# A change to a kernel

A Trainium2 kernel in raw Bass. Each change is traced through the code before it is run; then its result is given, and at the end why.

## The inputs

From the reference program:

~~~python
kernel_name = 'mk_metaformer_d1_conv_nhwc256_8ee2c2'
~~~

The reference program's inputs, by name, type and shape:

~~~text
x: float32 [4, 48, 48, 256]
L0_conv_sin: float32 [48, 48, 32]
L0_conv_cos: float32 [48, 48, 32]
L0_conv_mask: float32 [8, 2304, 2304]
L0_conv_Wq: float32 [256, 256]
L0_conv_bq: float32 [256]
L0_conv_Wk: float32 [256, 256]
L0_conv_bk: float32 [256]
L0_conv_Wv: float32 [256, 256]
L0_conv_bv: float32 [256]
L0_conv_dw_w: float32 [5, 5, 1, 256]
L0_conv_dw_b: float32 [256]
L0_conv_Wo: float32 [256, 256]
L0_conv_bo: float32 [256]
L0_ffn_W_gat: float32 [256, 16]
L0_ffn_att_src: float32 [4, 4]
L0_ffn_att_dst: float32 [4, 4]
L0_ffn_b_gat: float32 [16]
L0_ffn_ln_gamma: float32 [16]
L0_ffn_ln_beta: float32 [16]
L0_ffn_W1: float32 [4, 256, 512]
L0_ffn_b1: float32 [4, 512]
L0_ffn_W2: float32 [4, 512, 256]
L0_ffn_b2: float32 [4, 256]
L0_ffn_edge_index: int32 [2, 1048576]
~~~

## The kernel

This version passes the check below. Parts that the changes do not touch are left out, as marked.

~~~python
from contextlib import ExitStack
import numpy as np
import concourse.bass as bass
from concourse import mybir
F32 = mybir.dt.float32
F16 = mybir.dt.float16
BF16 = mybir.dt.bfloat16
I32 = mybir.dt.int32
I16 = mybir.dt.int16
U32 = mybir.dt.uint32
ALU = mybir.AluOpType
ACT = mybir.ActivationFunctionType
AX = mybir.AxisListType
REDUCE_MAX = bass.bass_isa.ReduceOp.max
B, H, W, C = 4, 48, 48, 256
NH, HD = 8, 32
N = H * W
M = B * N
P = 128
CC = C // P
TG = 3
GT = TG * P
GI = N // GT
# ... lines 24 to 32 stand in the diff
TR = HF + GHD
E = 1048576
EC = E // P
ET = 16
LO, HI = 6, 1536
NTILE = M // P
FC = GF // P
FG = 2
FT = FG * P
NFG = M // FT
# ... lines 43 to 49 left out
HALF = EC // 2
# ... lines 51 to 54 left out
class Steps:
    def __init__(self, eng, sem, start=0):
        self.eng, self.sem, self.start, self.n = eng, sem, start, 0
# ... lines 58 to 61 left out
    def mark(self, ins):
        self.n += 1
        ins.then_inc(self.sem, 1)
    def wait(self):
        self.eng.wait_ge(self.sem, self.start + self.n)
class Space:
    def __init__(self, nc, ctx, tag):
        self.nc, self.ctx, self.tag = nc, ctx, tag
    def sb(self, name, shape, dt=F32):
        return self.ctx.enter_context(self.nc.sbuf_tensor(f"{self.tag}_{name}", shape, dt))
    def ps(self, name, shape, dt=F32):
        return self.ctx.enter_context(self.nc.psum_tensor(f"{self.tag}_{name}", shape, dt))
    def sem(self, name):
        return self.ctx.enter_context(self.nc.semaphore(f"{self.tag}_{name}"))
def make_identity(pool, ident, sem):
    pool.memset(ident[:, :], 0.0).then_inc(sem, 1)
# ... lines 78 to 80 left out
def part_wait(eng, passed):
    eng.sem_inc(passed, 1)
def layernorm_stats(dve, step, x_tiles, stats, mean_var, tiles, passed):
    for t in range(tiles):
        step.mark(dve.bn_stats(stats[:, t, :], x_tiles[:, t, :]))
    step.wait()
    part_wait(dve, passed)
    for t in range(tiles):
        step.mark(dve.bn_aggr(mean_var[:, t, :], stats[:, t, :]))
    step.wait()
def reciprocal_root(dve, step, root, var, tmp, eps):
    step(dve.reciprocal(root[:, :], root[:, :]))
    step(dve.tensor_tensor(tmp[:, :], root[:, :], root[:, :], ALU.mult))
    step(dve.scalar_tensor_tensor(out=tmp[:, :], in0=var, scalar=eps, in1=tmp[:, :], op0=ALU.add, op1=ALU.mult))
    step(dve.tensor_scalar(tmp[:, :], tmp[:, :], -0.5, 1.5, ALU.mult, ALU.add))
# ... lines 96 to 101 stand in the diff
        x_in = [s.sb(f"x_in{i}", [P, TG, C]) for i in range(2)]
        x_norm = [s.sb(f"x_norm{i}", [P, TG, C]) for i in range(2)]
        stats = s.sb("stats", [P, TG, 6])
        mean_var = s.sb("mean_var", [P, TG, 2])
        rstd = s.sb("rstd", [P, TG])
        newton = s.sb("newton", [P, TG])
        ident = s.sb("ident", [P, P])
        xT = [s.sb(f"xT{i}", [P, CC, GT]) for i in range(2)]
        w = [s.sb(f"w{i}", [P, CC, C]) for i in range(5)]
        bias = s.sb("bias", [P, 5, CC])
        bv_row = s.sb("bv_row", [P, C])
        cos = s.sb("cos", [P, N])
        sin = s.sb("sin", [P, N])
# ... lines 115 to 119 left out
        hi = [[s.sb(f"hi{i}{j}", [P, CC, GT], F16) for j in range(2)] for i in range(2)]
        lo = [[s.sb(f"lo{i}{j}", [P, CC, GT], F16) for j in range(2)] for i in range(2)]
# ... lines 122 to 145 left out
        stored = [s.sem(f"stored{i}") for i in range(2)]
        zeroed = s.sem("zeroed")
        dve_s = s.sem("dve_s")
        passed = s.sem("passed")
# ... lines 150 to 157 left out
        def _(sp):
            for i, n in enumerate(["Wq", "Wq_swap", "Wk", "Wk_swap", "Wv"]):
                sp.dma_start(w[i][:, :, :], a[n].rearrange("(k p) n -> p k n", p=P)).then_inc(const_in, 16)
            for i, n in enumerate(["bq", "bq_swap", "bk", "bk_swap", "bv"]):
                sp.dma_start(bias[:, i, :], a[n]).then_inc(const_in, 16)
            sp.dma_start(bv_row[:, :], a["bv_row"].to_broadcast([P, C])).then_inc(const_in, 16)
            sp.dma_start(sign[:, :], a["sign"]).then_inc(const_in, 16)
            for r in range(P // HD):
                sp.dma_start(cos[r * HD:(r + 1) * HD, :], a["cos"]).then_inc(const_in, 16)
                sp.dma_start(sin[r * HD:(r + 1) * HD, :], a["sin"]).then_inc(const_in, 16)
            sp.wait_ge(zeroed, 1)
            pad = scr["v_pad"].rearrange("(m p) b n -> b p m n", p=P)
            for b in range(B):
                for row in (0, H + 2):
                    sp.dma_start(pad[b][:, :, row * W:(row + 2) * W],
                                 zeros[:, None, :].to_broadcast([P, CC, 2 * W])).then_inc(zeroed, 16)
            for g in range(NG):
# ... lines 175 to 178 left out
                sp.dma_start(pad[b][:, :, (gi * GR + 2) * W:(gi * GR + 2) * W + GT], v_chan[par][:, :, :])\
                    .then_inc(stored[par], 16)
                sp.dma_start(scr["v_rows"].rearrange("(g t p) c -> g p t c", t=TG, p=P)[g], v_tok[par][:, :, :])\
                    .then_inc(stored[par], 16)
                for i, name in enumerate(["q_parts", "k_parts"]):
                    dst = scr[name].rearrange("h s n -> (h s) n")[0:2 * C].rearrange("(s m p) n -> s p m n", m=CC, p=P)
                    sp.wait_ge(parts_ok, 2 * g + i + 1)
                    for sl, part in enumerate((hi, lo)):
                        sp.dma_start(dst[sl][:, :, tok:tok + GT], part[i][par][:, :, :]).then_inc(stored[par], 16)
            for par in range(2):
                sp.wait_ge(stored[par], 16 * STORES * NG // 2)
            sp.wait_ge(zeroed, 1 + 16 * 2 * B)
# ... lines 191 to 237 left out
        def _(act):
            def root(g):
                act.wait_ge(stats_ok, g + 1)
                act.activation(rstd[:, :], mean_var[:, :, 1], ACT.Sqrt, bias=eps[:, :]).then_inc(root_ok, 1)
            def take_turned(g):
                act.wait_ge(turn_done, g + 1)
                for m in range(CC):
                    act.activation(xT[g % 2][:, m, :], t_ps[:, m, :GT], ACT.Identity).then_inc(xT_ok, 1)
            act.sem_inc(lin_taken, LINS)
# ... lines 247 to 251 left out
            act.mul(bias[:, 2:4, :], bias[:, 2:4, :], HD ** -0.5).then_inc(act_const, 1)
            act.wait_ge(act_const, 1)
            for g in range(NG):
                par = g % 2
                for n in range(LINS):
# ... lines 257 to 262 left out
                    act.activation(lin[:, wi, m, :], o_ps[:, n % 4, :GT], ACT.Identity, bias=bias[:, wi, m:m + 1],
                                   scale=1.0 if wi < 2 else HD ** -0.5).then_inc(lin_taken, 1)
                if g + 2 < NG:
                    root(g + 2)
                if g >= 2:
                    act.wait_ge(stored[par], 16 * STORES * (g // 2))
                for m in range(CC):
                    act.wait_ge(lin_done, ALL * g + LINS + m + 1)
                    act.activation(v_chan[par][:, m, :], o_ps[:, 4 + m, :GT], ACT.Identity,
                                   bias=bias[:, 4, m:m + 1]).then_inc(chan_taken, 1)
                for n in range(2):
                    act.wait_ge(turned_ok, 2 * g + n + 1)
                    act.activation(hi[n][par][:, :, :], turned[n][:, :, :], ACT.Identity).then_inc(hi_ok, 1)
        @block.vector
        def _(dve):
# ... lines 278 to 280 left out
            def statistics(g):
                dve.wait_ge(x_ready[g % 2], 16 * (g // 2) + 16)
                layernorm_stats(dve, step, x_in[g % 2], stats, mean_var, TG, passed)
                dve.sem_inc(stats_ok, 1)
            def normalise(g):
# ... lines 286 to 294 left out
                dve.sem_inc(x_free, 1)
            def rotate(g, n):
                here = slice(g % GI * GT, (g % GI + 1) * GT)
# ... lines 298 to 304 left out
                dve.tensor_tensor(turned[n][:, :, :], turned[n][:, :, :], tmp[:, :, :],
                                  ALU.add).then_inc(turned_ok, 1)
                dve.wait_ge(turned_ok, 2 * g + n + 1)
                dve.sem_inc(lin_free, 1)
# ... lines 309 to 315 left out
            for g in range(NG):
# ... lines 317 to 323 left out
                if g >= 2:
                    dve.wait_ge(stored[par], 16 * STORES * (g // 2))
                dve.wait_ge(lin_done, ALL * g + ALL - 1)
                dve.tensor_tensor(v_tok[par][:, 0:2, :], o_ps[:, 4, :].rearrange("p (t c) -> p t c", t=2),
                                  bv_row[:, None, :].to_broadcast([P, 2, C]), ALU.add).then_inc(rows_taken, 1)
                dve.wait_ge(lin_done, ALL * g + ALL)
                dve.tensor_tensor(v_tok[par][:, 2, :], o_ps[:, 5, 0:C], bv_row[:, :], ALU.add).then_inc(rows_taken, 1)
                for n in range(2):
                    dve.wait_ge(hi_ok, 2 * g + n + 1)
                    dve.tensor_tensor(lo[n][par][:, :, :], turned[n][:, :, :], hi[n][par][:, :, :],
                                      ALU.subtract).then_inc(parts_ok, 1)
def attend(nc, a, scr):
    WHOLE = (4, 10, 16)
    UC = 9
    KC = N // 3
    EXP_LAG, TURN_LAG, AV_LAG = 4, 15, 4
    SPI = B * UC
    JPU, JPI = JM, B * JM
    ITER = NH * GI
    T_RING, PART_RING = 3, 9
    ctx = ExitStack()
    with ctx:
# ... lines 346 to 369 stand in the diff
        v_in = [s.sem(f"v_in{b}") for b in range(B)]
        mask_in = [s.sem(f"mask_in{t}") for t in range(TG)]
        score_done = s.sem("score_done")
        score_taken = s.sem("score_taken")
        max_ok = s.sem("max_ok")
        exp_ok = s.sem("exp_ok")
        turn_done = s.sem("turn_done")
        hi_ok = s.sem("hi_ok")
        lo_ok = s.sem("lo_ok")
        v_scaled = s.sem("v_scaled")
        v_hi_ok = s.sem("v_hi_ok")
# ... lines 381 to 388 stand in the diff
        def wait_chunk(eng, it, j):
            if j % JPU in WHOLE:
                eng.wait_ge(hi_ok, it * JPI + j + 1)
            else:
                eng.wait_ge(lo_ok, it * splits(JPI) + splits(j + 1))
        block = ctx.enter_context(nc.Block())
        q_scr, k_scr = (scr[n].rearrange("h s n -> (h s) n")[0:2 * C].rearrange("(s c) n -> s c n", c=C)
                        for n in ("q_parts", "k_parts"))
        def loads(sp, h, g, new_head, first):
            it = h * GI + g
            for b in range(B):
                if b == 3:
                    for t in range(TG):
                        if not first:
                            sp.wait_ge(score_taken, 2 + SPI * it - UC + 3 * t + 3)
                        sp.dma_start(mask[t][:, :], a["mask"].rearrange("h (g t p) m -> h g t p m", t=TG, p=P)[h, g, t])\
                            .then_inc(mask_in[t], 16)
                if not first:
                    sp.wait_ge(score_done, SPI * it - SPI + UC * b + UC)
                for r in range(2):
                    sp.dma_start(q_sb[b][2 * HD * r:2 * HD * (r + 1), :],
                                 q_scr[r:r + 1, bass.ds(h * HD, HD), bass.ds(g * GT + b * N, GT)]
                                 .to_broadcast([2, HD, GT])).then_inc(q_in[b], 16)
                if new_head:
                    for r in range(2):
                        sp.dma_start(k_sb[b][2 * HD * r:2 * HD * (r + 1), :],
                                     k_scr[:, bass.ds(h * HD, HD), b * N:(b + 1) * N]).then_inc(k_in[b], 16)
        def load_v(sp, h):
            for b in range(B):
                if not (isinstance(h, int) and h == 0):
                    sp.wait_ge(v_ok[b], h)
                    part_wait(sp, passed)
# ... lines 421 to 424 left out
        def head(sp, h):
            loads(sp, h, 0, True, isinstance(h, int) and h == 0)
            if isinstance(h, int) and h == 0:
# ... lines 428 to 430 left out
            if not (isinstance(h, int) and h == NH - 1):
                load_v(sp, h + 1)
            with sp.Fori(V_AT, GI) as g:
                loads(sp, h, g, False, False)
        @block.sync
        def _(sp):
            head(sp, 0)
            with sp.Fori(1, NH - 1) as h:
                head(sp, h)
            head(sp, NH - 1)
        @block.gpsimd
# ... lines 442 to 458 stand in the diff
                pool.tensor_scalar(v_rows[b][:, :, :], v_rows[b][:, :, :], V_SCALE, None, ALU.mult).then_inc(v_scaled, 1)
                pool.wait_ge(v_scaled, h * B + b + 1)
                part_wait(pool, passed)
                pool.tensor_copy(v_sb[b][:, :, 0:HD], v_rows[b][:, :, :]).then_inc(v_hi_ok, 1)
                for i, j in enumerate(WHOLE):
# ... lines 464 to 473 stand in the diff
                    for b in range(B):
                        unit(h, g, b)
                for b in range(B):
                    unit(h, GI - 1, b)
                    parts_of_v(h + 1, b)
            with pool.Fori(0, GI) as g:
# ... lines 480 to 501 stand in the diff
            for k in ks:
                b, c = k // UC, k % UC
                if not (static and it >= ITER):
                    t, part = c // 3, c % 3
                    if c == 0:
                        pe.wait_ge(q_in[b], it * 32 + 32)
                        pe.wait_ge(k_in[b], h * 32 + 32)
                    pe.wait_ge(score_taken, it * SPI + k + 1)
                    for c0, n in ((0, 512), (512, KC - 512)):
                        last = pe.matmul(score_ps[k % 2][:, c0:c0 + n], q_sb[b][:, t * P:(t + 1) * P],
                                         k_sb[b][:, part * KC + c0:part * KC + c0 + n], start=True, stop=True)
                    last.then_inc(score_done, 1)
                for jj in range(2):
                    j = 2 * (k - TURN_LAG) + jj
                    if not (static and not 0 <= it * JPI + j < ITER * JPI):
                        tb, tj = j // JPU % B, j % JPU
                        if tj == 0:
                            pe.wait_ge(exp_ok, it * SPI + (j // JPU) * UC + UC)
                        if not (static and it * JPI + j < T_RING):
                            wait_chunk(pe, it, j - T_RING)
# ... lines 522 to 530 left out
        DRAIN = range(0, TURN_LAG + (AV_LAG + 1) // 2)
        @block.tensor
        def _(pe):
            pe.sem_inc(turn_done, JPI)
            pe.sem_inc(av_done, PART_RING)
            pe.wait_ge(ident_ok, 2)
            pe_steps(pe, 0, 0, True, 0, range(SPI))
            with pe.Fori(1, GI) as g:
                pe_steps(pe, 0, g, False, g, range(SPI))
            with pe.Fori(1, NH) as h:
                pe_steps(pe, h, 0, True, h * GI, range(SPI))
                with pe.Fori(1, GI) as g:
                    pe_steps(pe, h, g, False, h * GI + g, range(SPI))
            pe_steps(pe, NH, 0, True, ITER, DRAIN)
        def act_steps(act, it, ks):
            static = isinstance(it, int)
            for k in ks:
                e = k - EXP_LAG
                if not (static and not 0 <= it * SPI + e < ITER * SPI):
                    b, c = e // UC % B, e % UC
                    t, part = c // 3, c % 3
# ... lines 552 to 558 stand in the diff
                        tj = j % JPU
# ... lines 560 to 573 stand in the diff
            with act.Fori(1, ITER) as it:
                act_steps(act, it, range(SPI))
            act_steps(act, ITER, DRAIN)
        def dve_steps(dve, it, ks):
            static = isinstance(it, int)
            for k in ks:
                b, c = k // UC, k % UC
                if not (static and it >= ITER):
                    t, part = c // 3, c % 3
                    if b == 0 and part == 0:
                        dve.wait_ge(mask_in[t], it * 16 + 16)
                    dve.wait_ge(score_done, it * SPI + k + 1)
                    dve.wait_ge(turn_done, it * JPI + b * JPU + (part + 1) * JPU // 3)
# ... lines 587 to 620 stand in the diff
    def columns(q):
        off = q % 5 - 2
        here = slice(max(0, -off), W - max(0, off))
        return here, slice(here.start + off, here.stop + off)
# ... lines 625 to 632 stand in the diff
        yT = [s.sb(f"yT{i}", [P, CC, GT]) for i in range(2)]
        x2 = [s.sb(f"x2{i}", [P, TG, C]) for i in range(2)]
        x_norm = s.sb("x_norm", [P, TG, C])
        tT = [s.sb(f"tT{i}", [P, CC, GT]) for i in range(2)]
        node = [s.sb(f"node{i}", [P, TG, HF + 2 * GHD]) for i in range(2)]
        prod = s.sb("prod", [P, 2, TG, HF])
        stats = s.sb("stats", [P, TG, 6])
# ... lines 640 to 643 left out
        ident = s.sb("ident", [P, P])
        diag = s.sb("diag", [P, CC, NP, P])
        taps = s.sb("taps", [P, CC, TAPS])
        dw_b = s.sb("dw_b", [P, CC])
        wo = s.sb("wo", [P, CC, C])
        bo_row = s.sb("bo_row", [P, C])
        w_gat = s.sb("w_gat", [P, CC, HF])
        att_rows = s.sb("att_rows", [P, 2, HF])
        conv_ps = [s.ps(f"conv{m}", [P, 512]) for m in range(CC)]
        o_ps = s.ps("o_ps", [P, 4, C])
        t_ps = s.ps("t_ps", [P, CC, 512])
        h_ps = s.ps("h_ps", [P, TG, HF])
        ident_ok = s.sem("ident_ok")
        const_in = s.sem("const_in")
# ... lines 658 to 665 stand in the diff
        conv_done = s.sem("conv_done")
        yT_ok = s.sem("yT_ok")
        o_done = s.sem("o_done")
        x2_ok = s.sem("x2_ok")
        stats_ok = s.sem("stats_ok")
        root_ok = s.sem("root_ok")
        norm_ok = s.sem("norm_ok")
        turn_done = s.sem("turn_done")
        tT_ok = s.sem("tT_ok")
        h_done = s.sem("h_done")
        node_ok = s.sem("node_ok")
        stored = [s.sem(f"stored{i}") for i in range(2)]
        dve_s = s.sem("dve_s")
        passed = s.sem("passed")
        NCONST = 8
        x_v = a["x"].rearrange("(g t p) c -> g p t c", t=TG, p=P)
# ... lines 682 to 687 stand in the diff
            sp.dma_start(taps[:, :, :], a["dw_w"]).then_inc(const_in, 16)
            sp.dma_start(dw_b[:, :], a["dw_b"]).then_inc(const_in, 16)
            sp.dma_start(wo[:, :, :], a["Wo"].rearrange("(k p) n -> p k n", p=P)).then_inc(const_in, 16)
            sp.dma_start(bo_row[:, :], a["bo_row"].to_broadcast([P, C])).then_inc(const_in, 16)
            sp.dma_start(w_gat[:, :, :], a["W_gat"].rearrange("(k p) n -> p k n", p=P)).then_inc(const_in, 16)
# ... lines 693 to 711 stand in the diff
            with sp.Fori(0, B) as b:
                with sp.Fori(0, GI // 2) as gp:
                    for par in range(2):
                        sp.wait_ge(in_free, b * GI + gp * 2 + par + 1)
                        load(b, gp * 2 + par, b * GI + gp * 2 + par, par)
            sp.wait_ge(in_free, NG + 1)
            load(0, 0, 0, 0)
        @block.gpsimd
        def _(pool):
            make_identity(pool, ident, ident_ok)
            pool.wait_ge(const_in, 16 * NCONST)
            with pool.Fori(0, NG // 2) as i:
                for par in range(2):
# ... lines 725 to 728 left out
                    pool.tensor_tensor(x_res[par][:, :, :], x_res[par][:, :, :],
                                       bo_row[:, None, :].to_broadcast([P, TG, C]), ALU.add).then_inc(x_res_ok, 1)
# ... lines 731 to 738 left out
        def _(act):
            def turn(g, par):
                act.wait_ge(turn_done, g + 1)
                for m in range(CC):
                    act.activation(tT[par][:, m, :], t_ps[:, m, :GT], ACT.Identity).then_inc(tT_ok, 1)
                act.wait_ge(tT_ok, 2 * g + 2)
                act.dma_start(tT_v[:, :, bass.ds(g * GT, GT)], tT[par][:, :, :]).then_inc(stored[par], 16)
            def store_nodes(g, par):
                act.wait_ge(node_ok, g + 1)
                act.dma_start(node_v[g], node[par][:, :, :]).then_inc(stored[par], 16)
            def one(g, i, par, first):
# ... lines 750 to 752 left out
                act.dma_start(x2_v[g], x2[par][:, :, :]).then_inc(stored[par], 16)
                act.wait_ge(stats_ok, g + 1)
                act.activation(rstd[:, :], mean_var[:, :, 1], ACT.Sqrt, bias=eps[:, :]).then_inc(root_ok, 1)
                if not first:
                    store_nodes(g - 1, 1 - par)
            def close():
                turn(NG - 1, 1)
                store_nodes(NG - 1, 1)
            pairs(act, one, close)
            for par in range(2):
                act.wait_ge(stored[par], 48 * NG // 2)
# ... lines 764 to 777 stand in the diff
                for t in range(TG):
                    for m in range(CC):
                        last = pe.transpose(t_ps[:, m, t * P:(t + 1) * P], x_norm[:, t, m * P:(m + 1) * P], ident[:, :])
                last.then_inc(turn_done, 1)
                pe.wait_ge(tT_ok, 2 * g + 2)
                for t in range(TG):
# ... lines 784 to 787 left out
            def one(g, i, par, first):
                pe.wait_ge(yT_ok, 2 * g + 2)
                if not first:
                    pe.wait_ge(x2_ok, g)
                for t in range(TG):
                    for k in range(CC):
                        last = pe.matmul(o_ps[:, t, :], yT[par][:, k, t * P:(t + 1) * P], wo[:, k, :],
# ... lines 795 to 799 left out
            pe.wait_ge(const_ok, 1)
            pe.wait_ge(const_in, 16 * NCONST)
            conv(0, 0, 0)
            pairs(pe, one, lambda: turn(NG - 1, 1))
        @block.vector
        def _(dve):
# ... lines 806 to 814 stand in the diff
                for n, q in enumerate(PE_TAPS):
                    last = dve.tensor_scalar(diag[:, m, n, :], ident[:, :], taps[:, m, q:q + 1], None, ALU.mult)
            last.then_inc(const_ok, 1)
            def add_taps(par, taps_of):
                for q in taps_of:
                    for m in range(CC):
                        view = win[par][:, m, :].rearrange("p (r w) -> p r w", w=W)
                        here, there = columns(q)
                        sums = acc[:, m, :].rearrange("p (r w) -> p r w", w=W)
                        step(dve.scalar_tensor_tensor(out=sums[:, :, here], in0=view[:, q // 5:q // 5 + GR, there],
                                                      scalar=taps[:, m, q:q + 1], in1=sums[:, :, here],
# ... lines 826 to 842 stand in the diff
                dve.wait_ge(h_done, g + 1)
                dve.tensor_copy(node[par][:, :, 0:HF], h_ps[:, :, :])
                for k in range(2):
                    step(dve.tensor_tensor(prod[:, k, :, :], h_ps[:, :, :],
                                           att_rows[:, k, None, :].to_broadcast([P, TG, HF]), ALU.mult))
                for k in range(2):
                    last = dve.tensor_reduce(node[par][:, :, HF + k * GHD:HF + (k + 1) * GHD],
                                             prod[:, k, :, :].rearrange("p t (h x) -> p t h x", x=NX), AX.X, ALU.add)
                last.then_inc(node_ok, 1)
            begin_mix(0, 0)
            end_mix(0, 0)
            MIX = step.n
            FEATURES = 2
            PER = (MIX - 1) + 2 * TG + 5 + FEATURES
            def one(g, i, par, first):
                step.start, step.n = MIX + g * PER - (0 if first else FEATURES), 0
                begin_mix(i + par, 1 - par)
                dve.wait_ge(o_done, g + 1)
                dve.wait_ge(x_res_ok, g + 1)
                if not (isinstance(i, int) and i == 0):
                    dve.wait_ge(stored[par], 48 * i)
                dve.tensor_tensor(x2[par][:, :, :], o_ps[:, 0:TG, :], x_res[par][:, :, :], ALU.add).then_inc(x2_ok, 1)
                dve.wait_ge(x2_ok, g + 1)
                dve.sem_inc(x_free, 1)
                layernorm_stats(dve, step, x2[par], stats, mean_var, TG, passed)
                dve.sem_inc(stats_ok, 1)
# ... lines 869 to 884 left out
def combine(nc, scr, out):
# ... lines 886 to 901 left out
    for name, shape in (("last_keys", (P, LAST_COLS)),):
        scr[name] = nc.dram_tensor(f"scr_{name}", shape, I32, kind="Internal").ap()
    ctx = ExitStack()
    with ctx:
# ... lines 906 to 909 left out
        kind, way, moves = (move_space[:, i * EC:(i + 1) * EC] for i in range(3))
# ... lines 911 to 917 left out
        def carve(space, at, *dims):
            size = int(np.prod(dims))
            names = " ".join(f"d{k}" for k in range(len(dims)))
            view = space[:, at:at + size]
            if len(dims) > 1:
                view = view.rearrange(f"p ({names}) -> p {names}", **{f"d{k}": d for k, d in enumerate(dims)})
# ... lines 924 to 930 left out
        for i in range(B_RING):
            view, at = carve(halves, at, HI)
            one_hi.append(view)
        for i in range(L_RING):
            view, at = carve(halves, at, ET, P)
            at_p.append(view)
            view, at = carve(halves, at, ET, NTILE)
# ... lines 938 to 941 left out
        for i in range(RING):
            view, at = carve(floats, at, NX, FG, C)
            y_all.append(view)
            view, at = carve(floats, at, FG, C)
# ... lines 946 to 948 left out
        for i in range(2):
            view, at = carve(words, at, NTILE, HF)
            work.append(view)
        sums, at = carve(words, at, NTILE, TR)
# ... lines 953 to 974 left out
        lo = s.sb("lo", [P, ET])
        hi = s.sb("hi", [P, ET])
# ... lines 977 to 982 left out
        part = [s.sb(f"part{i}", [P, ET, TR], F16) for i in range(3)]
# ... lines 984 to 996 left out
        ident = s.sb("ident", [P, P])
# ... lines 998 to 1005 left out
        acc = s.ps("acc", [P, 3, 512])
# ... lines 1007 to 1009 left out
        turn_ps = [acc[:, n, :] for n in range(3)]
# ... lines 1011 to 1023 left out
        passed = s.sem("passed")
# ... lines 1025 to 1045 left out
        evac_ok = s.sem("evac_ok")
# ... lines 1047 to 1090 left out
        def _(sp):
            sp.dma_start(nodes[:, :, :], scr["nodes"].rearrange("(t p) f -> p t f", p=P)).then_inc(const_in, 16)
            for dst, n in ((b_gat, "b_gat"), (gamma, "ln_gamma"), (beta, "ln_beta")):
                sp.dma_start(dst[:, :], a[n].to_broadcast([P, HF])).then_inc(const_in, 16)
            sp.dma_start(eps[:, :], a["ln_eps"].to_broadcast([P, 1])).then_inc(const_in, 16)
# ... lines 1096 to 1100 left out
            def load_group(g, slot):
                sp.wait_ge(h_done, NX * 2 * (g + 1))
                sp.dma_start(tT[slot][:, :, :],
                             scr["tT"].rearrange("(m p) n -> p m n", p=P)[:, :, bass.ds(g * FT, FT)]).then_inc(t_in[slot], 16)
# ... lines 1105 to 1112 left out
            for x in range(NX):
                sp.dma_start(w2[:, x, :, :], a["W2"][x].rearrange("(k p) c -> p k c", p=P)).then_inc(weights_in, 16)
                sp.dma_start(b2_row[:, x, :], a["b2"][x:x + 1, :].to_broadcast([P, C])).then_inc(weights_in, 16)
            for i in range(2):
                sp.sem_inc(y_stored[i], 16)
# ... lines 1118 to 1142 left out
            for g in range(G_PACK + G_EDGE, NFG):
# ... lines 1144 to 1147 left out
                if g == NFG - 2:
                    sp.wait_ge(evac_ok, 1)
# ... lines 1150 to 1156 left out
        def _(pool):
# ... lines 1158 to 1175 left out
            def body(c, slot):
                for par in range(2):
                    pool.wait_ge(decoded, 2 * c + par + 1)
                    pool.wait_ge(weight_ok, 2 * c + par + 1)
                    part_wait(pool, passed)
# ... lines 1181 to 1189 left out
        def _(act):
            act.wait_ge(exp_in, 1)
            act.sem_inc(gelu_ok, 2)
            act.activation(loops[:, :, HF:], work[0][:, :, 0:GHD], ACT.Exp)
            act.activation(last_val[:, :, HF:], work[1][:, :, 0:GHD], ACT.Exp).then_inc(exp_out, 1)
# ... lines 1195 to 1198 left out
            def gelu(g, e):
                act.wait_ge(y_done, 1 + g * NX + e)
                for h in range(2):
                    act.wait_ge(h_done, 2 * NX * 2 + (g * NX + e) * 2 + h + 1)
                    for c in range(2):
                        last = act.activation(hidden[e % 2][:, 2 * h + c, :], h_ps[:, h, c, :], ACT.Gelu,
                                              bias=b1[:, e, 2 * h + c:2 * h + c + 1])
# ... lines 1206 to 1210 left out
            def body(c, slot):
                for par in range(2):
                    act.wait_ge(logit_ok, 2 * c + par + 1)
                    act.activation(val[:, :, HF:], logit[:, :, :], ACT.Exp).then_inc(exp_out, 1)
# ... lines 1215 to 1230 left out
            act.activation(small[2][:, :], small[1][:, :], ACT.Sqrt, bias=eps[:, :]).then_inc(root_out, 1)
# ... lines 1232 to 1234 left out
            act.activation(gates[:, :, :], score[:, :, :], ACT.Exp).then_inc(root_out, 1)
# ... lines 1236 to 1241 left out
        def _(pe):
            pe.sem_inc(h_done, 2 * NX * 2)
            pe.sem_inc(y_done, 2)
# ... lines 1245 to 1309 left out
            for n in range(3):
                pe.matmul(acc[:AROWS, n, :], zeros[:, 0:AROWS], zeros[:, :], start=False, stop=True,
                          skip_group_check=True)
            pe.matmul(times_ps[:, 0:NTILE], zeros[:, 0:P], zeros[:, 0:NTILE], start=False, stop=True,
                      skip_group_check=True).then_inc(acc_done, 1)
# ... lines 1315 to 1318 left out
            pe.wait_ge(evac_ok, 1)
# ... lines 1320 to 1334 left out
        def _(dve):
            step = Steps(dve, dve_s)
            def take_output(g, e):
                dve.wait_ge(y_stored[e % 2], 16 + 16 * (g * (NX // 2) + e // 2))
                dve.wait_ge(y_done, 2 + g * NX + e + 1)
                dve.tensor_tensor(y[e % 2][:, :, :], y_ps[e % 2][:, :, :],
                                  b2_row[:, e, None, :].to_broadcast([P, FG, C]), ALU.add).then_inc(y_taken, 1)
# ... lines 1342 to 1352 left out
            dve.tensor_reduce(peak[:, :], src_logit.rearrange("p t h -> p h t"), AX.X, ALU.max).then_inc(peak_ok, 1)
# ... lines 1354 to 1364 left out
            dve.sem_inc(table_ok, 1)
# ... lines 1366 to 1369 left out
            dve.sem_inc(exp_in, 1)
# ... lines 1371 to 1375 left out
            dve.sem_inc(limit_ok, 1)
            dve.wait_ge(weights_in, 16 * NWEIGHTS)
            dve.sem_inc(y_taken, 2)
# ... lines 1379 to 1382 left out
            dve.sem_inc(wide_ok, 1)
# ... lines 1384 to 1390 left out
            dve.sem_inc(weight_ok, 2)
# ... lines 1392 to 1432 left out
            def process(n, i, par, parts, dt, g):
# ... lines 1434 to 1449 left out
                whole = val
                for k in range(parts - 1):
# ... lines 1452 to 1455 left out
                    whole = rest
# ... lines 1457 to 1503 left out
            def shift(rows, d, half):
                end = min(HALF * (half + 1), EC - d)
                here, there = slice(HALF * half, end), slice(HALF * half + d, end + d)
# ... lines 1507 to 1665 left out
def metaformer(nc, a, out):
# ... lines 1667 to 1675 left out
    scr = {n: nc.dram_tensor(f"scr_{n}", shape, dt, kind="Internal").ap() for n, (shape, dt) in shapes.items()}
# ... lines 1677 to 1694 left out
~~~

## The check

Each version is built for the chip and then run in the instruction-level simulator with its race detector on. The run must end, and the outputs must be finite and agree with the reference within bounds. A version can fail by a data race, a semaphore race, a deadlock, NaN or inf, wrong values, a read of memory that it has not written, or a refusal by the build. The simulator fills memory that was never written with NaN and refuses most reads of bytes that still belong to an earlier tile.

## Change 1, to the kernel above

~~~diff
--- before.py
+++ after.py
@@ -24,9 +24,9 @@
 NG = M // GT
 GR = GT // W
 PH, PW = H + 4, W + 4
-VS = 3 * HD
+VS = 2 * HD + 1
 V_SCALE = 64.0
-P_SHIFT = 14 * float(np.log(2.0))
+P_SCALE = float(1 << 14)
 JM = N // P
 NX, GF, GHD = 4, 512, 4
 HF = GHD * NX
@@ -96,6 +96,7 @@
     step(dve.tensor_tensor(root[:, :], root[:, :], tmp[:, :], ALU.mult))
 def project_and_pack(nc, a, scr):
     scr["v_rows"] = nc.dram_tensor("scr_v_rows", (M, C), F32, kind="Internal").ap()
+    scr["att_rows"] = nc.dram_tensor("scr_att_rows", (M, C), F32, kind="Internal").ap()
     ctx = ExitStack()
     with ctx:
         s = Space(nc, ctx, "qkv")
@@ -346,24 +347,25 @@
         s = Space(nc, ctx, "att")
         q_sb = [s.sb(f"q{b}", [P, GT], F16) for b in range(B)]
         k_sb = [s.sb(f"k{b}", [P, N], F16) for b in range(B)]
-        v_sb = [s.sb(f"v{b}", [P, JM, VS], F16) for b in range(B)]
+        v_sb = [s.sb(f"v{b}", [P, JM, VS + 1], F16) for b in range(B)]
         mask = [s.sb(f"mask{t}", [P, N]) for t in range(TG)]
         prob = [s.sb(f"prob{b}", [P, TG, N]) for b in range(B)]
         row_max = [s.sb(f"row_max{i}", [P, TG, 3]) for i in range(2)]
         neg_max = [s.sb(f"neg_max{i}", [P, TG]) for i in range(2)]
-        shift = s.sb("shift", [P, 3])
-        junk = s.sb("junk", [P, 3])
         pair = [s.sb(f"pair{i}", [P, 2 * GT], F16) for i in range(PART_RING)]
         hi = [p[:, 0:GT] for p in pair]
         lo = [p[:, GT:] for p in pair]
         whole = [p[:, :].bitcast(F32) for p in pair]
         v_rows = [s.sb(f"v_rows{b}", [P, JM, HD]) for b in range(B)]
-        v_whole = [s.sb(f"v_whole{b}", [P, len(WHOLE), VS]) for b in range(B)]
-        out_sb = [s.sb(f"out{i}", [VS, GT]) for i in range(2)]
+        v_whole = [s.sb(f"v_whole{b}", [P, len(WHOLE), HD + 1]) for b in range(B)]
+        out_sb = [s.sb(f"out{i}", [P, TG, VS]) for i in range(2)]
+        out_sum = s.sb("out_sum", [P, TG, HD])
+        att_sb = [s.sb(f"att{i}", [P, TG, HD]) for i in range(2)]
         ident = s.sb("ident", [P, P])
         score_ps = [s.ps(f"score{i}", [P, 1024]) for i in range(2)]
         turn_ps = [s.ps(f"turn{i}", [P, 512]) for i in range(T_RING)]
-        out_ps = s.ps("out_ps", [P, 512])
+        out_bank = s.ps("out_ps", [P, 512])
+        out_ps = [out_bank[:, i * 256:i * 256 + TG * VS].rearrange("p (t v) -> p t v", v=VS) for i in range(2)]
         ident_ok = s.sem("ident_ok")
         q_in = [s.sem(f"q_in{b}") for b in range(B)]
         k_in = [s.sem(f"k_in{b}") for b in range(B)]
@@ -381,8 +383,9 @@
         v_ok = [s.sem(f"v_ok{b}") for b in range(B)]
         av_done = s.sem("av_done")
         evac_ok = s.sem("evac_ok")
+        joined = s.sem("joined")
+        att_ok = s.sem("att_ok")
         stored = [s.sem(f"stored{i}") for i in range(2)]
-        shift_ok = s.sem("shift_ok")
         passed = s.sem("passed")
         def splits(j):
             return j // JPU * (JPU - len(WHOLE)) + sum(1 for k in range(j % JPU) if k not in WHOLE)
@@ -442,17 +445,25 @@
         def _(pool):
             make_identity(pool, ident, ident_ok)
             for b in range(B):
-                pool.memset(v_whole[b][:, :, HD:2 * HD], 0.0)
-                pool.memset(v_whole[b][:, :, 2 * HD:], 1.0)
+                pool.memset(v_whole[b][:, :, HD:], V_SCALE)
+                pool.memset(v_sb[b][:, :, HD:HD + 1], V_SCALE)
+            att_v = scr["att_rows"].rearrange("(b g t p) (h d) -> b g h p t d", b=B, t=TG, p=P, d=HD)
             def unit(h, g, b):
                 u = (h * GI + g) * B + b
                 pool.wait_ge(evac_ok, u + 1)
-                dst = scr["att"].rearrange("k (h d) n -> h k d n", d=HD)
-                for k in range(2):
-                    pool.dma_start(dst[h, k, :, bass.ds(g * GT + b * N, GT)],
-                                   out_sb[b % 2][k * HD:(k + 1) * HD, :]).then_inc(stored[b % 2], 16)
-                pool.dma_start(scr["att_sum"][bass.ds(h, 1), bass.ds(g * GT + b * N, GT)],
-                               out_sb[b % 2][2 * HD:2 * HD + 1, :]).then_inc(stored[b % 2], 16)
+                part_wait(pool, passed)
+                pool.tensor_tensor(out_sum[:, :, :], out_sb[b % 2][:, :, 0:HD], out_sb[b % 2][:, :, HD + 1:], ALU.add)\
+                    .then_inc(joined, 1)
+                pool.wait_ge(stored[b % 2], 16 * ((h * GI + g) * (B // 2) + b // 2))
+                part_wait(pool, passed)
+                pool.wait_ge(joined, u + 1)
+                part_wait(pool, passed)
+                pool.tensor_tensor(att_sb[b % 2][:, :, :], out_sum[:, :, :],
+                                   out_sb[b % 2][:, :, HD:HD + 1].to_broadcast([P, TG, HD]), ALU.divide)\
+                    .then_inc(att_ok, 1)
+                pool.wait_ge(att_ok, u + 1)
+                part_wait(pool, passed)
+                pool.dma_start(att_v[b, g, h], att_sb[b % 2][:, :, :]).then_inc(stored[b % 2], 16)
             def parts_of_v(h, b):
                 pool.wait_ge(v_in[b], h * 16 + 16)
                 part_wait(pool, passed)
@@ -464,10 +475,9 @@
                     pool.tensor_copy(v_whole[b][:, i, 0:HD], v_rows[b][:, j, :])
                 pool.wait_ge(v_hi_ok, h * B + b + 1)
                 part_wait(pool, passed)
-                pool.tensor_tensor(v_sb[b][:, :, HD:2 * HD], v_rows[b][:, :, :], v_sb[b][:, :, 0:HD], ALU.subtract)\
+                pool.tensor_tensor(v_sb[b][:, :, HD + 1:VS], v_rows[b][:, :, :], v_sb[b][:, :, 0:HD], ALU.subtract)\
                     .then_inc(v_ok[b], 1)
             for b in range(B):
-                pool.memset(v_sb[b][:, :, 2 * HD:], 1.0)
                 parts_of_v(0, b)
             with pool.Fori(0, NH - 1) as h:
                 with pool.Fori(0, GI - 1) as g:
@@ -480,22 +490,26 @@
                 for b in range(B):
                     unit(NH - 1, g, b)
             for i in range(2):
-                pool.wait_ge(stored[i], 48 * ITER * B // 2)
+                pool.wait_ge(stored[i], 16 * ITER * B // 2)
         def multiply(pe, h, new_head, it, j):
             ab, aj = j // JPU % B, j % JPU
             if aj == 0:
                 if not (new_head and j < 0 and isinstance(h, int) and h == 0):
                     pe.wait_ge(v_ok[ab], h + (0 if new_head and j < 0 else 1))
-                if not (isinstance(it, int) and it * B + j // JPU == 0):
-                    pe.wait_ge(evac_ok, it * B + j // JPU)
+                if not (isinstance(it, int) and it * B + j // JPU <= 1):
+                    pe.wait_ge(evac_ok, it * B + j // JPU - 1)
             wait_chunk(pe, it, j)
             if aj in WHOLE:
-                last = pe.matmul(out_ps[:VS, :GT], v_whole[ab][:, WHOLE.index(aj), :],
-                                 whole[aj % PART_RING], start=(aj == 0), stop=(aj == JPU - 1))
+                for t in range(TG):
+                    last = pe.matmul(out_ps[ab % 2][:, t, 0:HD + 1], whole[aj % PART_RING][:, t * P:(t + 1) * P],
+                                     v_whole[ab][:, WHOLE.index(aj), :], start=False, stop=False,
+                                     skip_group_check=True)
             else:
                 for part in (hi, lo):
-                    last = pe.matmul(out_ps[:VS, :GT], v_sb[ab][:, aj, :], part[aj % PART_RING],
-                                     start=(aj == 0 and part is hi), stop=(aj == JPU - 1 and part is lo))
+                    for t in range(TG):
+                        last = pe.matmul(out_ps[ab % 2][:, t, :], part[aj % PART_RING][:, t * P:(t + 1) * P],
+                                         v_sb[ab][:, aj, 0:VS], start=(aj == 0 and part is hi and t == 0),
+                                         stop=(aj == JPU - 1 and part is lo and t == TG - 1), skip_group_check=True)
             last.then_inc(av_done, 1)
         def pe_steps(pe, h, g, new_head, it, ks):
             static = isinstance(it, int)
@@ -552,7 +566,8 @@
                     if part == 0:
                         act.wait_ge(max_ok, it * B * TG + e // 3 + 1)
                     span = prob[b][:, t, part * KC:(part + 1) * KC]
-                    act.activation(span, span, ACT.Exp, bias=neg_max[b % 2][:, t:t + 1]).then_inc(exp_ok, 1)
+                    act.activation(span, span, ACT.Exp, bias=neg_max[b % 2][:, t:t + 1], scale=-1.0)\
+                        .then_inc(exp_ok, 1)
                 for jj in range(2):
                     j = 2 * (k - TURN_LAG) + jj
                     if not (static and not 0 <= it * JPI + j < ITER * JPI + AV_LAG):
@@ -560,14 +575,15 @@
                         if not (static and not 0 <= it * JPI + j < ITER * JPI):
                             act.wait_ge(turn_done, JPI + it * JPI + j + 1)
                             part = (whole if tj in WHOLE else hi)[tj % PART_RING]
-                            act.activation(part[:, :], turn_ps[tj % T_RING][:, :GT], ACT.Identity)\
+                            act.activation(part[:, :], turn_ps[tj % T_RING][:, :GT], ACT.Identity, scale=P_SCALE)\
                                 .then_inc(hi_ok, 1)
                         if tj == AV_LAG - 1 and not (static and it * JPI + j < JPU):
                             u = j // JPU - 1
                             ub = u % B
                             act.wait_ge(av_done, PART_RING + it * JPI + (u + 1) * JPU)
-                            act.wait_ge(stored[ub % 2], 48 * (it * 2 + u // 2))
-                            act.activation(out_sb[ub % 2][:, :], out_ps[:VS, :GT], ACT.Identity).then_inc(evac_ok, 1)
+                            if not (static and it * B + u < 2):
+                                act.wait_ge(att_ok, it * B + u - 1)
+                            act.activation(out_sb[ub % 2][:, :, :], out_ps[ub % 2], ACT.Identity).then_inc(evac_ok, 1)
         @block.scalar
         def _(act):
             act_steps(act, 0, range(SPI))
@@ -587,34 +603,33 @@
                     part_wait(dve, passed)
                     dve.tensor_tensor_reduce(out=prob[b][:, t, part * KC:(part + 1) * KC],
                                              in0=score_ps[k % 2][:, :KC], in1=mask[t][:, part * KC:(part + 1) * KC],
-                                             scale=1.0, scalar=-3e38, op0=ALU.add, op1=ALU.max,
+                                             scale=-1.0, scalar=3e38, op0=ALU.add, op1=ALU.min,
                                              accum_out=row_max[b % 2][:, t, part:part + 1]).then_inc(score_taken, 1)
-                    if part == 2:
-                        dve.wait_ge(score_taken, 2 + it * SPI + k + 1)
-                        part_wait(dve, passed)
-                        dve.tensor_tensor_reduce(out=junk[:, :], in0=row_max[b % 2][:, t, :], in1=shift[:, :],
-                                                 scale=-1.0, scalar=3e38, op0=ALU.add, op1=ALU.min,
-                                                 accum_out=neg_max[b % 2][:, t:t + 1]).then_inc(max_ok, 1)
+                if c % 3 == 0 and not (static and it * SPI + k == 0):
+                    rb, rt = (k - 1) // UC % B, (k - 1) % UC // 3
+                    dve.wait_ge(score_taken, 2 + it * SPI + k)
+                    part_wait(dve, passed)
+                    dve.tensor_reduce(neg_max[rb % 2][:, rt:rt + 1], row_max[rb % 2][:, rt, :], AX.X, ALU.min)\
+                        .then_inc(max_ok, 1)
                 for jj in range(2):
                     j = 2 * (k - TURN_LAG) + jj
                     if not (static and not 0 <= it * JPI + j < ITER * JPI) and j % JPU not in WHOLE:
                         tj = j % JPU
                         dve.wait_ge(hi_ok, it * JPI + j + 1)
-                        dve.tensor_tensor(lo[tj % PART_RING][:, :], turn_ps[tj % T_RING][:, :GT],
-                                          hi[tj % PART_RING][:, :], ALU.subtract).then_inc(lo_ok, 1)
+                        dve.scalar_tensor_tensor(out=lo[tj % PART_RING][:, :], in0=turn_ps[tj % T_RING][:, :GT],
+                                                 scalar=P_SCALE, in1=hi[tj % PART_RING][:, :], op0=ALU.mult,
+                                                 op1=ALU.subtract).then_inc(lo_ok, 1)
         @block.vector
         def _(dve):
             dve.sem_inc(score_taken, 2)
-            dve.memset(shift[:, :], -P_SHIFT).then_inc(shift_ok, 1)
-            dve.wait_ge(shift_ok, 1)
             dve_steps(dve, 0, range(SPI))
             with dve.Fori(1, ITER) as it:
                 dve_steps(dve, it, range(SPI))
             dve_steps(dve, ITER, DRAIN)
 def mix_and_normalise(nc, a, scr):
     TAPS = 25
-    PE_TAPS = [17] + [q for q in range(13, TAPS) if q != 17]
-    DVE_TAPS = list(range(13))
+    PE_TAPS = [17] + [q for q in range(14, TAPS) if q != 17]
+    DVE_TAPS = [2] + [q for q in range(14) if q != 2]
     EARLY = 3
     WIN = (GR + 4) * W
     NP = len(PE_TAPS)
@@ -625,8 +640,7 @@
     ctx = ExitStack()
     with ctx:
         s = Space(nc, ctx, "mix")
-        att = [s.sb(f"att{i}", [P, 3, CC, GT]) for i in range(2)]
-        denom = s.sb("denom", [P, NH * M // P])
+        att = [s.sb(f"att{i}", [P, TG, C]) for i in range(2)]
         win = [s.sb(f"win{i}", [P, CC, WIN]) for i in range(2)]
         x_res = [s.sb(f"x_res{i}", [P, TG, C]) for i in range(2)]
         acc = s.sb("acc", [P, CC, GT])
@@ -658,8 +672,6 @@
         const_ok = s.sem("const_ok")
         in_ready = [s.sem(f"in_ready{i}") for i in range(2)]
         in_free = s.sem("in_free")
-        denom_in = s.sem("denom_in")
-        denom_ok = s.sem("denom_ok")
         x_ready = s.sem("x_ready")
         x_free = s.sem("x_free")
         x_res_ok = s.sem("x_res_ok")
@@ -682,6 +694,7 @@
         x2_v = scr["x2"].rearrange("(g t p) c -> g p t c", t=TG, p=P)
         node_v = scr["nodes"].rearrange("(g t p) f -> g p t f", t=TG, p=P)
         tT_v = scr["tT"].rearrange("(m p) n -> p m n", p=P)
+        att_v = scr["att_rows"].rearrange("(g t p) c -> g p t c", t=TG, p=P)
         block = ctx.enter_context(nc.Block())
         @block.sync
         def _(sp):
@@ -693,19 +706,8 @@
             sp.dma_start(att_rows[:, 0, :], a["att_src"].to_broadcast([P, HF])).then_inc(const_in, 16)
             sp.dma_start(att_rows[:, 1, :], a["att_dst"].to_broadcast([P, HF])).then_inc(const_in, 16)
             sp.dma_start(eps[:, :], a["ln_eps"].to_broadcast([P, 1])).then_inc(const_in, 16)
-            sp.dma_start(denom[:, :], scr["att_sum"].rearrange("h (q n) -> (h q) n", q=P // NH)).then_inc(denom_in, 16)
-            sp.wait_ge(denom_ok, 1)
-            sp.dma_start(scr["denom"].rearrange("h (q n) -> (h q) n", q=P // NH), denom[:, :]).then_inc(denom_in, 16)
-            sp.wait_ge(denom_in, 32)
             def load(b, gi, g, par):
-                for k in range(2):
-                    sp.dma_start(att[par][:, k, :, :],
-                                 scr["att"].rearrange("k (m p) n -> k p m n", p=P)[k, :, :, bass.ds(g * GT, GT)])\
-                        .then_inc(in_ready[par], 16)
-                for m in range(CC):
-                    sp.dma_start(att[par][:, 2, m, :],
-                                 scr["denom"].rearrange("(m h) n -> m h n", m=CC)[m, :, None, bass.ds(g * GT, GT)]
-                                 .to_broadcast([P // HD, HD, GT])).then_inc(in_ready[par], 16)
+                sp.dma_start(att[par][:, :, :], att_v[g]).then_inc(in_ready[par], 16)
                 sp.dma_start(win[par][:, :, :],
                              scr["v_pad"].rearrange("(m p) b n -> b p m n", p=P)[b, :, :, bass.ds(gi * (GR * W), WIN)])\
                     .then_inc(in_ready[par], 16)
@@ -764,14 +766,17 @@
         @block.tensor
         def _(pe):
             def conv(g, i, par):
-                pe.wait_ge(in_ready[par], 80 * i + 80)
+                pe.wait_ge(in_ready[par], 32 * i + 32)
                 for m in range(CC):
                     view = win[par][:, m, :].rearrange("p (r w) -> p r w", w=W)
                     sums = conv_ps[m][:, :GT].rearrange("p (r w) -> p r w", w=W)
                     for n, q in enumerate(PE_TAPS):
                         here, there = columns(q)
-                        last = pe.matmul(sums[:, :, here], diag[:, m, n, :], view[:, q // 5:q // 5 + GR, there],
-                                         start=(n == 0), stop=(n == NP - 1), skip_group_check=True)
+                        pe.matmul(sums[:, :, here], diag[:, m, n, :], view[:, q // 5:q // 5 + GR, there],
+                                  start=(n == 0), stop=False, skip_group_check=True)
+                    for t in range(TG):
+                        last = pe.matmul(conv_ps[m][:, t * P:(t + 1) * P], att[par][:, t, m * P:(m + 1) * P],
+                                         ident[:, :], start=False, stop=(t == TG - 1), skip_group_check=True)
                 last.then_inc(conv_done, 1)
             def turn(g, par):
                 pe.wait_ge(norm_ok, g + 1)
@@ -806,9 +811,6 @@
             step = Steps(dve, dve_s)
             dve.sem_inc(in_free, 2)
             dve.sem_inc(x_free, 2)
-            dve.wait_ge(denom_in, 16)
-            step(dve.reciprocal(denom[:, :], denom[:, :]))
-            dve.sem_inc(denom_ok, 1)
             dve.wait_ge(const_in, 16 * NCONST)
             dve.wait_ge(ident_ok, 2)
             for m in range(CC):
@@ -826,17 +828,19 @@
                                                       op0=ALU.mult, op1=ALU.add), lag=1)
                 step.wait()
             def begin_mix(i, par):
-                dve.wait_ge(in_ready[par], 80 * i + 80)
-                step(dve.tensor_tensor(att[par][:, 0, :, :], att[par][:, 0, :, :], att[par][:, 1, :, :], ALU.add))
-                step(dve.scalar_tensor_tensor(out=acc[:, :, :], in0=att[par][:, 0, :, :], scalar=1.0 / V_SCALE,
-                                              in1=att[par][:, 2, :, :], op0=ALU.mult, op1=ALU.mult))
-                add_taps(par, DVE_TAPS[:EARLY])
+                dve.wait_ge(in_ready[par], 32 * i + 32)
+                part_wait(dve, passed)
+                q = DVE_TAPS[0]
+                for m in range(CC):
+                    step.mark(dve.tensor_scalar(acc[:, m, :], win[par][:, m, q // 5 * W:q // 5 * W + GT],
+                                                taps[:, m, q:q + 1], dw_b[:, m:m + 1], ALU.mult, ALU.add))
+                step.wait()
+                add_taps(par, DVE_TAPS[1:EARLY])
             def end_mix(g, par):
                 add_taps(par, DVE_TAPS[EARLY:])
                 dve.wait_ge(conv_done, g + 1)
                 for m in range(CC):
-                    dve.scalar_tensor_tensor(out=yT[par][:, m, :], in0=conv_ps[m][:, :GT], scalar=dw_b[:, m:m + 1],
-                                             in1=acc[:, m, :], op0=ALU.add, op1=ALU.add).then_inc(yT_ok, 1)
+                    dve.tensor_tensor(yT[par][:, m, :], conv_ps[m][:, :GT], acc[:, m, :], ALU.add).then_inc(yT_ok, 1)
                 dve.wait_ge(yT_ok, 2 * g + 2)
                 dve.sem_inc(in_free, 1)
             def features(g, par):
~~~

### Trace

1. The hunks, in order.
 - Constants: `VS` 96 -> 65; `P_SHIFT` becomes `P_SCALE` = 16384.
 - `project_and_pack`: new DRAM scratch `att_rows` (M, C).
 - `attend` buffers: `v_sb` rows 66 wide, `v_whole` 33 wide, `out_sb` [P, 3, 65], new `out_sum` and `att_sb`. `out_bank` is cut in two halves at columns 0 and 256. New sems `joined`, `att_ok`; `shift_ok` is gone.
 - Pool: constant columns, and a `unit` that adds, divides and stores.
 - PE `multiply`: probabilities stationary, `evac_ok` wait one unit looser.
 - ACT: `scale=-1.0`, `scale=P_SCALE`, `att_ok` wait before evacuation.
 - DVE: negated scores with min; the row reduce moves to the next step; `lo` by `scalar_tensor_tensor`.
 - `mix_and_normalise`: tap split 11/14, `att` as token rows added by PE into `conv_ps`, `denom` removed, `in_ready` 80 -> 32, `begin_mix` rewritten.

2. Widths and scaling. `v_sb` columns 0..31 hold hi, 32 holds 64.0, 33..64 hold lo. `HD + 1:VS` is 33:65, 32 wide, and `out_sb[...][:, :, HD + 1:]` is also 32 wide. The row sum is scaled by 64 and by `P_SCALE`, as is the numerator, so both factors cancel in `ALU.divide`. The largest f16 probability is 16384, below the f16 limit. Values close.

3. Sign chain. `scale=-1.0, scalar=3e38, op0=ALU.add, op1=ALU.min` leaves -(s+m) in `prob` and -max in `row_max`. `neg_max` is the min over the three parts, -max. ACT computes exp(-1 * -(s+m) - max), which is right.

4. Pool ring. ACT overwrites `out_sb[U % 2]` after `att_ok >= U - 1`, so units 0..U-2 have been divided. For local u = -1 at it = 1, U = 3 and the wait is 2, correct. `att_sb` is rewritten at unit U after `stored >= 16 * (U // 2)`. The final wait is 16*48*4/2 = 1536, that is 96 stores per parity. `out_sum` is guarded by the pool's own `att_ok` wait. These close.

5. Written bits in `out_bank`. The first matmul of a unit (aj = 0, hi, t = 0) has start set and clears the whole bank's bits; t = 1, 2 then overwrite their columns and later ones add. The other half's bits are cleared too, but its sums are finished, because PE multiplies go in program order. Data stays. Values close.

6. Is the bank itself safe? ACT evacuates unit U by reading `out_ps[ub % 2]` after the hi copy of chunk 3 of unit U+1. PE starts unit U+1 after `evac_ok >= U` (units 0..U-1 only) and `wait_chunk` for chunk 0. Neither follows the evacuation of U, so PE may write columns 256.. while ACT reads columns 0.. of the same bank. The Trainium skill's PSUM page says two engines on one bank and quadrant collide even at disjoint columns. The old wait excluded this; the new one does not. The exact place of the multiply call is in left-out lines, but the printed waits alone give no order. A bank conflict is possible; whether the two overlap in time depends on the schedule, since PE has score matmuls and transposes between the last multiply of U and the first of U+1.

7. The moved row reduce, first trips. At it = 0, k = 0 it is skipped. At k = 3: `rb, rt` = 0, 0 and the wait is `2 + 0 + 3` = 5; the initial 2 plus scores 0, 1, 2 give 5. At k = 9: rb = 0, rt = 2, wait 11, right. In the loop at it = 1, k = 0: rb = (-1)//9 % 4 = 3, rt = 8//3 = 2, wait 2 + 36 = 38, right. ACT's exp of e at step k = e + 4 needs the reduce issued by DVE at step 3*(e//3) + 3 at the latest, so nothing circular arises in the middle.

8. The last call, `dve_steps(dve, ITER, DRAIN)`. ITER = 8*6 = 48, SPI = 36. DRAIN = range(0, 15 + 5//2) = range(0, 17). Score work is under `if not (static and it >= ITER):` and is skipped. The old `if part == 2:` stood inside that guard. The new `if c % 3 == 0 and not (static and it * SPI + k == 0):` stands one level out, beside `for jj`. Does it fire in the drain?
 - k = 0: wait `score_taken >= 2 + 1728 + 0` = 1730. Total increments are `dve.sem_inc(score_taken, 2)` plus 1728 reductions = 1730. It passes and does the last tile.
 - k = 3: c = 3, 3 % 3 == 0, and 1731 is not 0, so the block is emitted. The wait is `score_taken >= 1733`.
 
 `score_taken` is incremented only by DVE's own `sem_inc` and score reductions, all of them behind it. DVE stops at k = 3 for ever.

9. What hangs with it. At drain k = 3 no `lo` chunk of the drain has been made that way for k = 4..16. PE's `wait_chunk` on `lo_ok`, ACT's `av_done` and the pool's `evac_ok` for the last units stay unmet. The block never ends.

10. The mix phase. `att_v[g]` and `win` make 2 * 16 = 32 per load, matching `32 * i + 32`. Stationary `att[par][:, t, ...]` with `ident` moving adds its transpose into `conv_ps`; tap 17 has zero offset and starts every column. DVE frees the input after `conv_done`, which covers PE's read of `att`. These close.

11. Step counts in mix. The removed `step(dve.reciprocal(denom...))` was the one step that `(MIX - 1)` subtracted: old MIX = 1 + 2 + 26 = 29, per mix 28. Now `begin_mix` marks 2 and 13 taps add 26, so MIX = 28, yet `PER` still uses `(MIX - 1)` = 27. From g = 1, `step.start` is one short, and each later group adds one. That is a fault in the mix phase.

12. Weighing. The drain wait for 1733 against a total of 1730 is certain on every schedule. The `out_bank` conflict of step 6 comes earlier in time but is only possible, depending on overlap or on how strictly bank sharing is judged. The weak `PER` lies in the mix phase. The forecast is a hang in `attend`, with a bank conflict as the main alternative.

Verdict before the run: it deadlocks (chance of passing: 2 in 100).

### Result

The version was refused by the build.

~~~text
AssertionError: tensor_tensor on nc.gpsimd: divide with in0 dt.float32, in1 dt.float32 and out dt.float32 has no Pool-engine datapath: with a floating-point out the Pool engine runs only pow, or add, subtract and mult on floating-point inputs (neuron-cc: NCC_IBIR766 "the Pool engine only supports pow/add/subtract/mult for float TensorTensor", or NCC_IXCG966 / NCC_IXCG083 when in0 is a 32- or 64-bit integer); use nc.vector.tensor_tensor
  line 1682, in metaformer: attend(nc, a, scr)
  line 444, in attend: @block.gpsimd
  line 485, in _: unit(h, g, b)
  line 461, in unit: pool.tensor_tensor(att_sb[b % 2][:, :, :], out_sum[:, :, :],
~~~

## Why change 1 failed

Another version passed the same check. Against the failing version (the hunks that bear on the fault; 3 others are left out):

~~~diff
--- before.py
+++ after.py
@@ -359,13 +359,14 @@
         v_rows = [s.sb(f"v_rows{b}", [P, JM, HD]) for b in range(B)]
         v_whole = [s.sb(f"v_whole{b}", [P, len(WHOLE), HD + 1]) for b in range(B)]
         out_sb = [s.sb(f"out{i}", [P, TG, VS]) for i in range(2)]
+        over = [s.sb(f"over{i}", [P, TG]) for i in range(2)]
         out_sum = s.sb("out_sum", [P, TG, HD])
         att_sb = [s.sb(f"att{i}", [P, TG, HD]) for i in range(2)]
         ident = s.sb("ident", [P, P])
         score_ps = [s.ps(f"score{i}", [P, 1024]) for i in range(2)]
         turn_ps = [s.ps(f"turn{i}", [P, 512]) for i in range(T_RING)]
         out_bank = s.ps("out_ps", [P, 512])
-        out_ps = [out_bank[:, i * 256:i * 256 + TG * VS].rearrange("p (t v) -> p t v", v=VS) for i in range(2)]
+        out_ps = out_bank[:, 0:TG * VS].rearrange("p (t v) -> p t v", v=VS)
         ident_ok = s.sem("ident_ok")
         q_in = [s.sem(f"q_in{b}") for b in range(B)]
         k_in = [s.sem(f"k_in{b}") for b in range(B)]
@@ -384,9 +385,11 @@
         av_done = s.sem("av_done")
         evac_ok = s.sem("evac_ok")
         joined = s.sem("joined")
+        over_ok = s.sem("over_ok")
         att_ok = s.sem("att_ok")
         stored = [s.sem(f"stored{i}") for i in range(2)]
         passed = s.sem("passed")
+        OVER_AT = 6
         def splits(j):
             return j // JPU * (JPU - len(WHOLE)) + sum(1 for k in range(j % JPU) if k not in WHOLE)
         def wait_chunk(eng, it, j):
@@ -458,8 +461,10 @@
                 part_wait(pool, passed)
                 pool.wait_ge(joined, u + 1)
                 part_wait(pool, passed)
+                pool.wait_ge(over_ok, u + 1)
+                part_wait(pool, passed)
                 pool.tensor_tensor(att_sb[b % 2][:, :, :], out_sum[:, :, :],
-                                   out_sb[b % 2][:, :, HD:HD + 1].to_broadcast([P, TG, HD]), ALU.divide)\
+                                   over[b % 2][:, :, None].to_broadcast([P, TG, HD]), ALU.mult)\
                     .then_inc(att_ok, 1)
                 pool.wait_ge(att_ok, u + 1)
                 part_wait(pool, passed)
@@ -619,13 +624,18 @@
                         dve.scalar_tensor_tensor(out=lo[tj % PART_RING][:, :], in0=turn_ps[tj % T_RING][:, :GT],
                                                  scalar=P_SCALE, in1=hi[tj % PART_RING][:, :], op0=ALU.mult,
                                                  op1=ALU.subtract).then_inc(lo_ok, 1)
+                    if j % JPU == OVER_AT and not (static and not JPU <= it * JPI + j < (ITER + 1) * JPI):
+                        u = j // JPU - 1
+                        dve.wait_ge(evac_ok, it * B + u + 1)
+                        part_wait(dve, passed)
+                        dve.reciprocal(over[u % 2][:, :], out_sb[u % 2][:, :, HD]).then_inc(over_ok, 1)
         @block.vector
         def _(dve):
             dve.sem_inc(score_taken, 2)
             dve_steps(dve, 0, range(SPI))
             with dve.Fori(1, ITER) as it:
                 dve_steps(dve, it, range(SPI))
-            dve_steps(dve, ITER, DRAIN)
+            dve_steps(dve, ITER, range(0, TURN_LAG + OVER_AT // 2 + 1))
 def mix_and_normalise(nc, a, scr):
     TAPS = 25
     PE_TAPS = [17] + [q for q in range(14, TAPS) if q != 17]
@@ -857,7 +867,7 @@
             end_mix(0, 0)
             MIX = step.n
             FEATURES = 2
-            PER = (MIX - 1) + 2 * TG + 5 + FEATURES
+            PER = MIX + 2 * TG + 5 + FEATURES
             def one(g, i, par, first):
                 step.start, step.n = MIX + g * PER - (0 if first else FEATURES), 0
                 begin_mix(i + par, 1 - par)
~~~

The deciding rule comes from the message: with a floating-point output, `nc.gpsimd`'s `tensor_tensor` runs only `pow`, or `add`, `subtract` and `mult` on floating-point inputs. The new `unit` issues `pool.tensor_tensor(att_sb[b % 2][:, :, :], out_sum[:, :, :],` with `ALU.divide`. `out_sum`, `out_sb` and `att_sb` are all declared through `s.sb` with its default `dt=F32`, so the call matches the refused case exactly. The assertion fires while the Python code of `@block.gpsimd` emits this `unit`, before any schedule or semaphore value matters. The preceding `ALU.add` of the same `unit` passes.

The repair cures it. `dve.reciprocal(over[u % 2][:, :], out_sb[u % 2][:, :, HD])` computes the inverse on VectorE. The pool then does `ALU.mult` with `over[b % 2][:, :, None]`, a permitted operation, after `pool.wait_ge(over_ok, u + 1)`. `OVER_AT`, the new reciprocal block in `dve_steps` and the longer final range place that reciprocal for every unit. The sum's scale factors still cancel, since the product with the reciprocal equals the quotient up to rounding.

On a chip. The build refuses this version, so no program exists and nothing reaches a chip.

The trace in hindsight. The forecast of a deadlock failed because no step checked whether GpSimd can divide. Step 2 wrote that both factors "cancel in `ALU.divide`" and step 4 closed the pool ring; both assumed the operation existed on that engine. The printed hunk showed a new `ALU.divide` under `pool.`, where the passing code's `tensor_tensor` and `tensor_scalar` calls have only `ALU.mult`, `ALU.subtract` and `ALU.add`. The GPSIMD page names no divide, which called for a check.

Step 8 holds on recount: 2 + 1728 = 1730 increments against a wait for 1733. The printed hunks of the repair do not show how it removes this wait. Step 9 is off by one: DVE stops before the `jj` loop of k = 3, so that step's `lo` chunks (j = -24 and -23) are missing too. For step 6, the printed hunks show only that `out_ps` becomes one region of the bank; they do not show the `evac_ok` wait that would have to keep PE off it during the evacuation. Step 11's short `PER` is removed by `PER = MIX + ...`. None of the three was run in the failing version.

To carry over. When a change moves arithmetic to GpSimd, check each ALU operation with its dtypes against what that engine's `tensor_tensor` accepts before tracing semaphores: a floating-point divide there is refused at build, ahead of any hang.
